# A change to a kernel

A Trainium2 kernel in raw Bass. Each change is traced through the code before it is run; then its result is given, and at the end why.

## The inputs

The reference program's inputs, by name, type and shape:

~~~text
L0_attn_x: float32 [8, 512, 128]
L0_attn_W_in: float32 [4, 128, 776]
L0_attn_conv_w: float32 [4, 512, 4]
L0_attn_conv_b: float32 [4, 512]
L0_attn_dt_bias: float32 [4, 8]
L0_attn_A_log: float32 [4, 8]
L0_attn_D: float32 [4, 8]
L0_attn_gate_norm_w: float32 [4, 256]
L0_attn_W_out: float32 [4, 256, 128]
L0_attn_block_norm_w: float32 [4, 128]
L0_attn_final_norm_w: float32 [128]
L0_ffn_norm_weight: float32 [128]
L0_ffn_router_w: float32 [8, 128]
L0_ffn_sw1: float32 [128, 512]
L0_ffn_sb1: float32 [512]
L0_ffn_sw2: float32 [512, 128]
L0_ffn_sb2: float32 [128]
L0_ffn_ew1: float32 [8, 128, 512]
L0_ffn_eb1: float32 [8, 512]
L0_ffn_ew2: float32 [8, 512, 128]
L0_ffn_eb2: float32 [8, 128]
L0_c: float32 [8, 128]
L0_wmod: float32 [128, 768]
~~~

## The kernel

This version passes the check below. Parts that the changes do not touch are left out, as marked.

~~~python
import concourse.bass as bass
from concourse import mybir
from contextlib import ExitStack
F32 = mybir.dt.float32
BF16 = mybir.dt.bfloat16
F32R = mybir.dt.float32r
ACT = mybir.ActivationFunctionType
ALU = mybir.AluOpType
AX = mybir.AxisListType
P = 128
NB, L, DM = 8, 512, 128
NL, DI, NH, HD, DS = 4, 256, 8, 32, 128
CH = 128
NC = L // CH
NE, HE = 8, 512
STEPS = NL * NB
EXPLN = "natural_log_exp_and_others"
C_WDT, C_BNW, C_CW, C_CB, C_DTB, C_NA, C_D, C_GW = 0, 32, 33, 49, 53, 54, 55, 57
NPAR = 60
NX = NE + 1
HT = HE // P
F_B1, F_B2, F_NW, F_FW, F_RW = 0, NX * HT, NX * HT + NX, NX * HT + NX + 1, NX * HT + NX + 2
NPAR2 = F_RW + NE
K_ID, K_MASK, K_SEL, K_SELX = 0, 128, 640, 1664
K_SELD, K_M1, K_M2, K_EPS5, K_EPS8, K_TRI = 1920, 1952, 1953, 1954, 1955, 1956
NCST = K_TRI + 64
W_COL = [DI, DI + P, 2 * DI, 2 * DI + DS, 0, P]
X0, X1, TB, TC = 0, 1, 2, 3
TURN_BANK = [4, 6, 7, 4]
def wait(eng, sem, value):
    if isinstance(value, int) and value <= 0:
        return
    eng.wait_ge(sem, value)
def build(nc, x, w_in, w_out, par, cst, c_t, wmod, par2, w1, w2, out):
    ctx = ExitStack()
    with ctx:
        scope = [ctx]
        def sb(name, cols, dt=F32, parts=P):
            return scope[0].enter_context(nc.sbuf_tensor(name, [parts, cols], dt))
        def sem(name):
            return ctx.enter_context(nc.semaphore(name))
        bank = [ctx.enter_context(nc.psum_tensor(f"bank{i}", [P, 512], F32)) for i in range(8)]
        h = sb("h", NB * L)
        xT = sb("xT", NB * L)
        PAR = sb("PAR", NL * NPAR)
        CST = sb("CST", NCST)
        MOD = sb("MOD", 48)
        ident = CST[:, K_ID:K_ID + P]
# ... lines 49 to 57 left out
        RAW = [sb(f"RAW{w}", NX * HE) for w in range(2)]
        scope[0] = ExitStack()
        WA = [sb(f"WA{t}", P) for t in range(6)]
        WDT = sb("WDT", 32)
# ... lines 62 to 76 left out
        E = [sb(f"E{g}", 512) for g in range(2)]
        M = [sb(f"M{i}", 512) for i in range(4)]
        S = [None] + [sb(f"S{c}", DI) for c in range(1, NC)]
# ... lines 80 to 82 left out
        ti = [sb(f"ti{t}", 384) for t in range(2)]
        y2 = [sb(f"y2_{t}", L) for t in range(2)]
        sqy = [sb(f"sqy{t}", L) for t in range(2)]
        lnY, rY, o_sb = sb("lnY", L), sb("rY", L), sb("o_sb", L)
        xin = sb("xin", NB * L)
        bst, mv, rstd, lnv = sb("bst", 32 * 6), sb("mv", 64), sb("rstd", 32), sb("lnv", 32)
        xn = sqy
        cT, cS, wm = sb("cT", NB), sb("cS", NB), sb("wm", 6 * DM)
        gsg = sb("gsg", 16)
        scope[0].close()
        scope[0] = ctx
        WH = [sb(f"WH{w}", NX * HE, F32R) for w in range(2)]
        WL = [sb(f"WL{w}", NX * HE, F32R) for w in range(2)]
# ... lines 96 to 103 left out
        C3 = sb("C3", P, BF16)
        CT = sb("CT", L, BF16, parts=32)
        es, eb, ec, acc, fo, ob = [RAW[1][:, t * L:(t + 1) * L] for t in range(6)]
        B2 = sb("B2", NX)
        nb1 = sb("nb1", NX)
        gaf = sb("gaf", NB)
        s_cst, s_x, s_par, s_mod = sem("cst_in"), sem("x_in"), sem("par_in"), sem("mod_in")
        const_v, const_p = sem("const_v"), sem("const_p")
        bn_v, rstd_a, xn_v, xt_mm, xt_ev = sem("bn_v"), sem("rstd_a"), sem("xn_v"), sem("xt_mm"), sem("xt_ev")
        cs_a, mod_mm, mod_v = sem("cs_a"), sem("mod_mm"), sem("mod_v")
        wa = [sem(f"wa{t}") for t in range(6)]
        zc_a = sem("zc_a")
        tap_v = [sem(f"tap{t}_v") for t in range(4)]
        s_wo, p4_in = sem("wo_in"), sem("p4_in")
        wdt_a, hup, sqh_a, ms_mm, rb_a, hn_v = sem("wdt_a"), sem("hup"), sem("sqh_a"), sem("ms_mm"), sem("rb_a"), sem("hn_v")
        dt_mm, pj_mm, silu_a, dtc_v, dta_a, tr_mm = sem("dt_mm"), sem("pj_mm"), sem("silu_a"), sem("dtc_v"), sem("dta_a"), sem("tr_mm")
        g_mm, t_mm, t_ev, d_mm, e_a, m_v, y_mm = sem("g_mm"), sem("t_mm"), sem("t_ev"), sem("d_mm"), sem("e_a"), sem("m_v"), sem("y_mm")
        px_p, st_mm, s_v, e2_mm, e2_a, yi_mm = sem("px_p"), sem("st_mm"), sem("s_v"), sem("e2_mm"), sem("e2_a"), sem("yi_mm")
        dx_v, fin_v, fin_p, wos_a = sem("dx_v"), sem("fin_v"), sem("fin_p"), sem("wos_a")
        sq_a, ss_mm, ry_a, out_mm, o_v = sem("sq_a"), sem("ss_mm"), sem("ry_a"), sem("out_mm"), sem("o_v")
        s_ffw, s_out = sem("ffw_in"), sem("out_done")
        wh_a, wl_v, c3_v = sem("wh_a"), sem("wl_v"), sem("c3_v")
        pa, pv, pm_mm = sem("prep_a"), sem("prep_v"), sem("prep_mm")
        u_mm, r_a, hi_v, lo_v, dn_mm = sem("u_mm"), sem("r_a"), sem("hi_v"), sem("lo_v"), sem("dn_mm")
        bc_mm, b2_v = sem("bc_mm"), sem("b2_v")
        cb_mm, eo_a, ec_v, acc_p, fo_v, ft_mm, ob_a = [sem(n) for n in ("cb_mm", "eo_a", "ec_v", "acc_p", "fo_v", "ft_mm", "ob_a")]
        def steps(eng, body):
            body(0, A=True, B=False, C=False, N=True)
            body(1, A=True, B=True, C=False, N=True)
            body(2, A=True, B=True, C=True, N=True)
            with eng.Fori(3, STEPS - 1) as k:
                body(k, A=True, B=True, C=True, N=True)
            body(STEPS - 1, A=True, B=True, C=True, N=False)
            body(STEPS, A=False, B=True, C=True, N=False)
            body(STEPS + 1, A=False, B=False, C=True, N=False)
        def blocks(eng, body):
            body(0, prep=True)
            body(1, prep=True)
            with eng.Fori(2, NB - 1) as b:
                body(b, prep=True)
            body(NB - 1, prep=False)
        block = ctx.enter_context(nc.Block())
        @block.sync
        def _(sp):
            def rows(src, at, n):
                return src[bass.ds(at, P * n)].rearrange("(p n) -> p n", n=n)
            sp.dma_start(CST[:, :], cst).then_inc(s_cst, 16)
            for q in range(4):
                sp.dma_start(xin[:, q * 1024:(q + 1) * 1024].rearrange("p (n d) -> p n d", d=DM),
                             x[q * 1024:(q + 1) * 1024, :].rearrange("(n p) d -> p n d", p=P)).then_inc(s_x, 16)
            sp.dma_start(cT[:, :], c_t).then_inc(s_mod, 16)
            sp.dma_start(wm[:, :], wmod).then_inc(s_mod, 16)
            sp.dma_start(PAR[:, :], par).then_inc(s_par, 16)
            for t in range(6):
                sp.dma_start(WA[t][:, :], rows(w_in, t * P * P, P)).then_inc(wa[t], 16)
            sp.dma_start(PAR2[:, :], par2).then_inc(s_ffw, 16)
            for w, src in enumerate((w1, w2)):
                sp.dma_start(RAW[w][:, :], src).then_inc(s_ffw, 16)
            def body(k, A, B, C, N):
                if B:
                    j = k - 1
                    at_j = sp.snap(j // NB * (2 * DM * P))
                    wait(sp, wos_a, 2 * j)
                    sp.dma_start(WO_raw[:, :], rows(w_out, at_j, 2 * DM)).then_inc(s_wo, 16)
                if N:
                    at = [sp.snap((k + 1) // NB * (6 * P * P) + t * P * P) for t in range(6)]
                for t in range(6):
                    if N:
                        wait(sp, pj_mm, 6 * k + t + 1)
                        sp.dma_start(WA[t][:, :], rows(w_in, at[t], P)).then_inc(wa[t], 16)
                if A:
                    if B:
                        wait(sp, e2_mm, 2 * k)
                    wait(sp, dtc_v, 11 * k + 9)
                    for c in range(NC):
                        sp.dma_start(P4[:, c * CH:(c + 1) * CH], p2[32 * c:32 * c + 32, :]).then_inc(p4_in, 16)
            steps(sp, body)
            sp.wait_ge(s_ffw, 48)
            def store(b):
                first_row = sp.snap(b * L)
                sp.wait_ge(ob_a, b + 1)
                sp.dma_start(out[bass.ds(first_row, L), :].rearrange("(s p) d -> p s d", p=P),
                             ob.rearrange("p (s d) -> p s d", s=4)).then_inc(s_out, 16)
            store(0)
            with sp.Fori(1, NB) as b:
                store(b)
            sp.wait_ge(s_out, 16 * NB)
        @block.tensor
        def _(pe):
            mm = nc.tensor.matmul
            pe.wait_ge(cs_a, 1)
            pe.wait_ge(s_mod, 32)
            for i in range(6):
                ins = mm(bank[4][:, 8 * i:8 * i + 8], wm[:, i * DM:(i + 1) * DM], cS[:, :], start=True, stop=True)
            ins.then_inc(mod_mm, 1)
            pe.wait_ge(s_cst, 16)
            def turn_input(b):
                for half, free in enumerate((hup, xt_ev)):
                    wait(pe, xn_v, 3 * b + 2 + half)
                    wait(pe, free, b)
                    for n in range(4):
                        ins = nc.tensor.transpose(bank[half][:, n * P:(n + 1) * P],
                                                  xn[half][:, n * P:(n + 1) * P], ident)
                    ins.then_inc(xt_mm, 1)
            turn_input(0)
            with pe.Fori(1, NB) as b:
                turn_input(b)
            def body(k, A, B, C, N):
                j, i2 = k - 1, k - 2
                if A:
                    wait(pe, hn_v, k + 1)
                    wait(pe, wdt_a, k + 1)
                    wait(pe, e2_a, 2 * j)
                    for c in range(NC):
                        ins = mm(bank[4][32 * c:32 * c + 32, 0:CH], WDT[:, :], hn[:, c * CH:(c + 1) * CH],
                                 start=True, stop=True, tile_position=(0, 32 * c))
                    ins.then_inc(dt_mm, 1)
                def project(t):
                    wait(pe, wa[t], 16 * (k + 1))
                    wait(pe, tap_v[t - 2], 4 * (k + 1))
                    mm(bank[t % 2][:, :], WA[t][:, :], hn[:, :], start=True, stop=True).then_inc(pj_mm, 1)
                def square_mean():
                    wait(pe, sq_a, 2 * (i2 + 1))
                    if B:
                        wait(pe, t_ev, 4 * j + 2)
                    else:
                        wait(pe, fin_v, 4 * (i2 + 1))
                    mm(bank[6][:, :], mean256[:, :], sqy[0][:, :], start=True, stop=False)
                    mm(bank[6][:, :], mean256[:, :], sqy[1][:, :], start=False, stop=True).then_inc(ss_mm, 1)
                def project_out():
                    wait(pe, wos_a, 2 * (i2 + 1))
                    if B:
                        wait(pe, t_ev, 4 * j + 3)
                    mm(bank[7][:, :], WO[:, 0:DM], y2[0][:, :], start=True, stop=False)
                    mm(bank[7][:, :], WO[:, DM:2 * DM], y2[1][:, :], start=False, stop=True).then_inc(out_mm, 1)
# ... lines 239 to 363 left out
            def project_early(n, t):
                wait(pe, wa[t], 16 * (n + 1))
                wait(pe, hn_v, n + 1)
                mm(bank[t][:, :], WA[t][:, :], hn[:, :], start=True, stop=True).then_inc(pj_mm, 1)
# ... lines 368 to 377 left out
            def square_mean(n):
                wait(pe, pa, 11 * n + 1)
                wait(pe, pv, 25 * n)
                mm(bank[7][:, :], mean128[:, :], sqf[:, :], start=True, stop=True).then_inc(pm_mm, 1)
            def mean(n):
                wait(pe, pv, 25 * n + 2)
                wait(pe, pa, 11 * n + 2)
                wait(pe, ob_a, n - 1)
                mm(bank[7][:, :], mean128[:, :], xT[:, bass.ds(n * L, L)], start=True, stop=True).then_inc(pm_mm, 1)
            def variance(n):
                wait(pe, pa, 11 * n + 4)
                mm(bank[7][:, :], mean128[:, :], sqf[:, :], start=True, stop=True).then_inc(pm_mm, 1)
            def square_mean_2(n):
                wait(pe, pa, 11 * n + 7)
                mm(bank[7][:, :], mean128[:, :], sqf[:, :], start=True, stop=True).then_inc(pm_mm, 1)
            def logits(n):
                wait(pe, pv, 25 * n + 6)
                for c in range(4):
                    ins = mm(bank[7][:, 8 * c:8 * c + 8], nT[:, c * P:(c + 1) * P], PAR2[:, F_RW:F_RW + NE],
                             start=True, stop=True)
                ins.then_inc(pm_mm, 1)
            def turn_weights(n):
                wait(pe, pv, 25 * n + 24)
                for c in range(4):
                    ins = nc.tensor.transpose(bank[7][:, :].bitcast(BF16)[0:32, c * P:(c + 1) * P],
                                              C3[:, 32 * c:32 * c + 32], idb[:, :])
                ins.then_inc(pm_mm, 1)
            NEXT = {7: square_mean, 13: mean, 18: variance, 26: square_mean_2, 31: logits}
            OWN = {4: turn_weights}
            def body_ff(b, prep):
                first = isinstance(b, int) and b == 0
                for e in range(NX):
                    q = b * NX + e
                    down = not (first and e == 0)
                    ep = (e - 1) % NX
                    for t in range(HT):
                        if e == 0 and t == 0:
                            wait(pe, pv, 25 * b + 7)
                            wait(pe, pa, 11 * b + 10)
                        if first and t == 0:
                            wait(pe, wl_v, 2 * e + 1)
                        if t < HT - 1:
                            wait(pe, r_a, 2 * (HT - 1) * (q - 1) + 2 * t + 2)
                        else:
                            wait(pe, lo_v, HT * q)
                        w = slice(e * HE + t * P, e * HE + (t + 1) * P)
                        nh = nH[:, bass.ds((b % 2) * L, L)]
                        nl = nL[:, bass.ds((b % 2) * L, L)]
                        mm(bank[t][:, :], WH[0][:, w], nh, start=True, stop=False)
                        mm(bank[t][:, :], WL[0][:, w], nh, start=False, stop=False)
                        mm(bank[t][:, :], WH[0][:, w], nl, start=False, stop=True).then_inc(u_mm, 1)
                        if down:
                            down_product(q - 1, ep, t, first)
# ... lines 431 to 444 left out
                        mm(bank[6][:, :], selb[0:32, (ep - 1) * P:ep * P], CT[:, :],
                           start=True, stop=True).then_inc(cb_mm, 1)
            def down_product(q, e, t, first):
                if t == 0:
                    wait(pe, eo_a, q if e == 0 else q - 1)
                    if first:
                        wait(pe, wl_v, 2 * e + 2)
                if t < HT - 1:
                    wait(pe, r_a, 2 * (HT - 1) * q + 2 * t + 1)
                else:
                    wait(pe, hi_v, q + 1)
                w = slice(e * HE + t * P, e * HE + (t + 1) * P)
                dst = bank[4 + e % 2]
                mm(dst[:, :], WH[1][:, w], hH[t][:, :], start=(t == 0), stop=False)
                mm(dst[:, :], WL[1][:, w], hH[t][:, :], start=False, stop=False)
                wait(pe, lo_v, HT * q + t + 1)
                mm(dst[:, :], WH[1][:, w], hL[t][:, :], start=False, stop=(t == HT - 1)).then_inc(dn_mm, 1)
            def turn_out(b):
                wait(pe, fo_v, b + 1)
                for c in range(4):
                    ins = nc.tensor.transpose(bank[7][:, c * P:(c + 1) * P], fo[:, c * P:(c + 1) * P], ident)
                ins.then_inc(ft_mm, 1)
            pe.wait_ge(s_ffw, 48)
            pe.wait_ge(fin_v, 4 * STEPS)
            pe.wait_ge(o_v, STEPS)
            for e in range(NX):
                ins = mm(bank[7][:, e:e + 1], RAW[1][:, e * HE + (HT - 1) * P:(e + 1) * HE],
                         PAR2[:, F_B1 + HT * e + HT - 1:F_B1 + HT * e + HT], start=True, stop=True)
            ins.then_inc(bc_mm, 1)
            pe.wait_ge(b2_v, 2)
            for piece in NEXT.values():
# ... lines 476 to 484 left out
        def _(act):
            f = nc.scalar.activation
            act.wait_ge(s_mod, 32)
            f(cS[:, :], cT[:, :], ACT.Silu).then_inc(cs_a, 1)
            nc.scalar.preload_act_table_set(EXPLN)
            act.wait_ge(s_par, 16)
            act.wait_ge(s_cst, 16)
            na = PAR[:, :].rearrange("p (l n) -> p l n", n=NPAR)[:, :, C_NA]
            f(na, na, ACT.Exp).then_inc(rstd_a, 1)
            act.wait_ge(bn_v, 64)
            f(lnv[:, :], mv[:, :].rearrange("p (n two) -> p n two", two=2)[:, :, 1], ACT.Ln, bias=eps5).then_inc(rstd_a, 1)
            act.wait_ge(rstd_a, 2)
            f(rstd[:, :], lnv[:, :], ACT.Exp, scale=-0.5).then_inc(rstd_a, 1)
            act.wait_ge(mod_v, 6)
            with act.Fori(0, NB) as b:
                hb = act.snap(b * L)
                act.wait_ge(xt_mm, 2 * b + 1)
                f(h[:, bass.ds(hb, L)], bank[0][:, :], ACT.Identity, scale=MOD[:, bass.ds(b + 8, 1)],
                  bias=MOD[:, bass.ds(b, 1)]).then_inc(hup, 1)
                act.wait_ge(xt_mm, 2 * b + 2)
                f(xT[:, bass.ds(hb, L)], bank[1][:, :], ACT.Copy).then_inc(xt_ev, 1)
            def norm_square(n):
                wait(act, dt_mm, n)
                f(WDT[:, :], PAR[:, bass.ds(n // NB * NPAR + C_WDT, 32)], ACT.Copy).then_inc(wdt_a, 1)
                wait(act, hup, n + 1)
                wait(act, ms_mm, n)
                f(sqh[:, :], h[:, bass.ds(n % NB * L, L)], ACT.Square).then_inc(sqh_a, 1)
            def norm_root(n):
                wait(act, ms_mm, n + 1)
                wait(act, hn_v, n)
                f(lnm[:, :], bank[0][:, :], ACT.Ln, bias=eps5).then_inc(rb_a, 1)
                wait(act, rb_a, 2 * n + 1)
                f(rB[:, :], lnm[:, :], ACT.Exp, scale=-0.5).then_inc(rb_a, 1)
            def body(k, A, B, C, N):
                j, i2 = k - 1, k - 2
                def decay_exp(i):
                    wait(act, d_mm, 8 * j + i + 1)
                    wait(act, m_v, 8 * j + i - 1)
                    f(E[i % 2][:, :], bank[2 + i % 2][:, :], ACT.Exp).then_inc(e_a, 1)
                def turned(c):
                    wait(act, t_mm, 4 * j + c + 1)
                    if c == 0:
                        wait(act, px_p, 7 * j)
                        wait(act, st_mm, 2 * j)
                    f(xtok[c][:, :], bank[TURN_BANK[c]][:, 0:384], ACT.Copy).then_inc(t_ev, 1)
                nc.scalar.preload_act_table_set(EXPLN)
                if A:
# ... lines 532 to 614 left out
            norm_square(0)
            norm_root(0)
            steps(act, body)
            act.wait_ge(s_ffw, 48)
            act.wait_ge(hup, NB + STEPS)
            act.wait_ge(fin_v, 4 * STEPS)
            for e in range(NX):
                for w in range(2):
                    cs = slice(e * HE, (e + 1) * HE)
                    f(WH[w][:, cs], RAW[w][:, cs], ACT.Copy).then_inc(wh_a, 1)
            def root(n, count, eps):
                f(lnf[:, :], bank[7][:, :], ACT.Ln, bias=eps).then_inc(pa, 1)
                wait(act, pa, 11 * n + count)
                f(rf[:, :], lnf[:, :], ACT.Exp, scale=-0.5).then_inc(pa, 1)
            def square_h(n):
                f(sqf[:, :], h[:, bass.ds(n * L, L)], ACT.Square).then_inc(pa, 1)
            def root_h(n):
                wait(act, pm_mm, 6 * n + 1)
                root(n, 2, eps5)
            def square_x(n):
                wait(act, pv, 25 * n + 3)
                f(sqf[:, :], nT[:, :], ACT.Square).then_inc(pa, 1)
            def root_x(n):
                wait(act, pm_mm, 6 * n + 3)
                root(n, 5, eps5)
            def square_m(n):
                wait(act, pv, 25 * n + 5)
                f(sqf[:, :], nT[:, :], ACT.Square).then_inc(pa, 1)
            def root_m(n):
                wait(act, pm_mm, 6 * n + 4)
                root(n, 8, eps8)
            def halve(n):
                wait(act, pv, 25 * n + 6)
                f(nH[:, bass.ds((n % 2) * L, L)], nT[:, :], ACT.Copy).then_inc(pa, 1)
            def exp_logits(n):
                wait(act, pm_mm, 6 * n + 5)
                f(pr[:, :], bank[7][:, 0:32], ACT.Exp, scale=-1.0).then_inc(pa, 1)
            NEXT = {2: square_h, 8: root_h, 16: square_x, 20: root_x, 24: square_m, 28: root_m, 30: halve, 33: exp_logits}
            def finish(q, e):
                wait(act, dn_mm, HT * (q + 1))
                f(es if e == 0 else eb, bank[4 + e % 2][:, :], ACT.Identity, bias=B2[:, e:e + 1]).then_inc(eo_a, 1)
            def body_ff(b, prep):
                first = isinstance(b, int) and b == 0
                for e in range(NX):
                    q = b * NX + e
                    for t in range(HT):
                        if t < HT - 1:
                            bias = PAR2[:, F_B1 + HT * e + t:F_B1 + HT * e + t + 1]
                            wait(act, u_mm, HT * q + t + 1)
                            wait(act, dn_mm, HT * (q - 1) + t + 1)
                            f(hH[t][:, :], bank[t][:, :], ACT.Relu, bias=bias).then_inc(r_a, 1)
                            wait(act, lo_v, HT * (q - 1) + t + 1)
                            f(hr[t], bank[t][:, :], ACT.Relu, bias=bias).then_inc(r_a, 1)
                        if prep and HT * e + t in NEXT:
                            NEXT[HT * e + t](b + 1)
# ... lines 670 to 680 left out
                            wait(act, ec_v, NE * b + ep - 1 if e > 0 else NE * b - 1)
                        finish(q - 1, ep)
            def copy_out(b):
                wait(act, ft_mm, b + 1)
                wait(act, s_out, 16 * b)
                f(ob, bank[7][:, :], ACT.Copy).then_inc(ob_a, 1)
            for piece in NEXT.values():
                piece(0)
            act.wait_ge(b2_v, 2)
            blocks(act, body_ff)
            wait(act, ec_v, NE * NB - 1)
            finish(NB * NX - 1, NX - 1)
            copy_out(NB - 1)
        @block.vector
        def _(dve):
            tt, ts, stt = nc.vector.tensor_tensor, nc.vector.tensor_scalar, nc.vector.scalar_tensor_tensor
            cp = nc.vector.tensor_copy
            nc.vector.memset(mean128[:, :], 1.0 / DM).then_inc(const_v, 1)
            nc.vector.memset(mean256[:, :], 1.0 / DI).then_inc(const_v, 1)
            nc.vector.memset(ones_row[:, :], 1.0).then_inc(const_v, 1)
            nc.vector.memset(onesb[:, :], 1.0).then_inc(const_v, 1)
            dve.wait_ge(s_cst, 16)
            cp(idb[:, :], ident).then_inc(const_v, 1)
            cp(maskb[:, :], CST[:, K_MASK:K_MASK + 512]).then_inc(const_v, 1)
            cp(selb[:, :], CST[:, K_SEL:K_SEL + 1024]).then_inc(const_v, 1)
            ts(nselb[:, :], CST[:, K_SEL:K_SEL + 1024], -1.0, None, ALU.mult).then_inc(const_v, 1)
            cp(selxb[:, :], CST[:, K_SELX:K_SELX + 256]).then_inc(const_v, 1)
            dve.wait_ge(s_x, 64)
            with dve.Fori(0, 32) as n:
                nc.vector.bn_stats(bst[:, bass.ds(n * 6, 6)], xin[:, bass.ds(n * P, P)]).then_inc(bn_v, 1)
            dve.wait_ge(bn_v, 32)
            for n in range(32):
                nc.vector.bn_aggr(mv[:, 2 * n:2 * n + 2], bst[:, 6 * n:6 * n + 6]).then_inc(bn_v, 1)
            dve.wait_ge(mod_mm, 1)
            dve.wait_ge(rstd_a, 1)
            cp(MOD[:, :], bank[4][:, 0:48]).then_inc(mod_v, 1)
            ts(PAR[:, :].rearrange("p (l n) -> p l n", n=NPAR)[:, :, C_NA],
               PAR[:, :].rearrange("p (l n) -> p l n", n=NPAR)[:, :, C_NA], -1.0, None, ALU.mult).then_inc(const_p, 1)
# ... lines 719 to 725 left out
            dve.wait_ge(mod_v, 4)
            tt(m3[:, :, 2, :], m3[:, :, 2, :], g2, ALU.mult).then_inc(mod_v, 1)
            dve.wait_ge(mod_v, 5)
            stt(out=m3[:, :, 2, :], in0=m3[:, :, 2, :], scalar=0.25, in1=g2, op0=ALU.max, op1=ALU.mult).then_inc(mod_v, 1)
            dve.wait_ge(rstd_a, 3)
            mvv = mv[:, :].rearrange("p (n two) -> p n two", two=2)
            def normalise(b):
                xb = xin[:, bass.ds(b * L, L)]
                xnv = xn[0][:, :].rearrange("p (n d) -> p n d", d=DM)
                mean = mv[:, bass.ds(b * 8, 8)].rearrange("p (n two) -> p n two", two=2)[:, :, 0:1].to_broadcast([P, 4, DM])
                rs = rstd[:, bass.ds(b * 4, 4)].unsqueeze(2).to_broadcast([P, 4, DM])
                wait(dve, xt_mm, 2 * b)
                tt(xnv, xb.rearrange("p (n d) -> p n d", d=DM), mean, ALU.subtract).then_inc(xn_v, 1)
                wait(dve, xn_v, 3 * b + 1)
                tt(xnv, xnv, rs, ALU.mult).then_inc(xn_v, 1)
                cp(xn[1][:, :], xb).then_inc(xn_v, 1)
            normalise(0)
            with dve.Fori(1, NB) as b:
                normalise(b)
            def body(k, A, B, C, N):
                j, i2 = k - 1, k - 2
                if A:
                    pk = dve.snap(k // NB * NPAR)
                    wait(dve, dt_mm, k + 1)
                    ts(u[:, :], bank[4][:, 0:CH], PAR[:, bass.ds(pk + C_DTB, 1)], None, ALU.add).then_inc(dtc_v, 1)
                def tap(t, s):
                    cw = pk + C_CW + 4 * t
                    src = bank[t % 2]
                    if s == 0:
                        wait(dve, pj_mm, 6 * k + t + 1)
                        wait(dve, silu_a, 6 * (k - 1) + t + 1)
                        ts(cv[t][:, :], src[:, :], PAR[:, bass.ds(cw + 3, 1)], PAR[:, bass.ds(pk + C_CB + t, 1)],
                           ALU.mult, ALU.add).then_inc(tap_v[t], 1)
                    else:
                        wait(dve, tap_v[t], 4 * k + s)
                        stt(out=cv[t][:, s:L], in0=src[:, 0:L - s], scalar=PAR[:, bass.ds(cw + 3 - s, 1)],
                            in1=cv[t][:, s:L], op0=ALU.mult, op1=ALU.add).then_inc(tap_v[t], 1)
                def apply_decay(i):
                    c = i // 2
                    wait(dve, e_a, 8 * j + i + 1)
                    if i == 0:
                        wait(dve, g_mm, j + 1)
                    wait(dve, y_mm, 4 * j + c - 1)
                    tt(M[i % 4][:, :].rearrange("p (n t) -> p n t", n=4),
                       E[i % 2][:, :].rearrange("p (n t) -> p n t", n=4),
                       bank[5][:, c * CH:(c + 1) * CH].unsqueeze(1).to_broadcast([P, 4, CH]),
                       ALU.mult).then_inc(m_v, 1)
                def through(t):
                    wait(dve, silu_a, 6 * j + 1 + t)
                    wait(dve, fin_p, 4 * j - 2 + 2 * t)
                    ts(yt[t][:, :], xbc[t][:, :], PAR[:, bass.ds(pj + C_D + t, 1)], None, ALU.mult).then_inc(dx_v, 1)
                def softplus():
                    wait(dve, dta_a, 6 * k + 3)
                    wait(dve, tr_mm, k)
                    stt(out=dt_[:, :], in0=u[:, :], scalar=0.0, in1=ln1[:, :], op0=ALU.max, op1=ALU.add).then_inc(dtc_v, 1)
                def step_decay():
                    wait(dve, dtc_v, 11 * k + 2)
                    ts(dA[:, :], dt_[:, :], PAR[:, bass.ds(pk + C_NA, 1)], None, ALU.mult).then_inc(dtc_v, 1)
                def running_sum():
                    wait(dve, dtc_v, 11 * k + 3)
                    nc.vector.tensor_tensor_scan(cum[:, :], ones_row[:, :], dA[:, :], 0.0, ALU.mult, ALU.add).then_inc(dtc_v, 1)
                def part_0():
                    wait(dve, dtc_v, 11 * k + 4)
                    cp(p0[:, :], cum[:, :]).then_inc(dtc_v, 1)
                def rest_1():
                    wait(dve, dtc_v, 11 * k + 5)
                    stt(out=r1[:, :], in0=p0[:, :], scalar=CST[:, K_M1:K_M1 + 1], in1=cum[:, :],
                        op0=ALU.mult, op1=ALU.add).then_inc(dtc_v, 1)
                def part_1():
                    wait(dve, dtc_v, 11 * k + 6)
                    cp(p1[:, :], r1[:, :]).then_inc(dtc_v, 1)
                def rest_2():
                    wait(dve, dtc_v, 11 * k + 7)
                    stt(out=r2[:, :], in0=p1[:, :], scalar=CST[:, K_M2:K_M2 + 1], in1=r1[:, :],
                        op0=ALU.mult, op1=ALU.add).then_inc(dtc_v, 1)
                def part_2():
                    wait(dve, dtc_v, 11 * k + 8)
                    wait(dve, p4_in, 64 * k)
                    cp(p2[:, :], r2[:, :]).then_inc(dtc_v, 1)
                def decay_to_end():
                    wait(dve, dta_a, 6 * k + 4)
                    tt(wdec[:, :], dt_[:, :], ecs[:, :], ALU.mult).then_inc(dtc_v, 1)
                def chunk_decay():
                    wait(dve, dtc_v, 11 * k + 9)
                    ts(spend[:, :], CST[:, K_SELD:K_SELD + 32], p2[:, CH - 1:CH], None, ALU.mult).then_inc(dtc_v, 1)
                def scale_out():
                    wait(dve, out_mm, i2 + 1)
                    wait(dve, ry_a, 2 * i2 + 2)
                    wait(dve, hup, NB + i2)
                    tt(o_sb[:, :], bank[7][:, :], rY[:, :], ALU.mult).then_inc(o_v, 1)
# ... lines 816 to 894 left out
            def norm_apply(n):
                wait(dve, rb_a, 2 * n + 2)
                wait(dve, pj_mm, 6 * n)
                stt(out=hn[:, :], in0=h[:, bass.ds(n % NB * L, L)], scalar=PAR[:, bass.ds(n // NB * NPAR + C_BNW, 1)],
                    in1=rB[:, :], op0=ALU.mult, op1=ALU.mult).then_inc(hn_v, 1)
# ... lines 900 to 910 left out
            def v(ins, n=0, own=None):
                ins.then_inc(pv, 1)
                if own:
                    wait(dve, pv, 25 * n + own)
            def four(t):
                return t[:, :].rearrange("p (s e) -> p s e", s=4)
            def pairs(t):
                return t[:, :].rearrange("p (s e f) -> p s e f", s=4, e=NE)
            def add_mamba(n):
                xb = xT[:, bass.ds(n * L, L)]
                wait(dve, pa, 11 * n + 3)
                wait(dve, pv, 25 * n - 18)
                v(stt(out=nT[:, :], in0=h[:, bass.ds(n * L, L)], scalar=gaf[:, bass.ds(n, 1)], in1=rf[:, :],
                      op0=ALU.mult, op1=ALU.mult), n, 1)
                v(tt(xb, nT[:, :], xb, ALU.add), n, 2)
            def centre(n):
                wait(dve, pm_mm, 6 * n + 2)
                v(tt(nT[:, :], xT[:, bass.ds(n * L, L)], bank[7][:, :], ALU.subtract))
            def modulate(n):
                wait(dve, pa, 11 * n + 6)
                v(tt(nT[:, :], nT[:, :], rf[:, :], ALU.mult), n, 4)
                v(ts(nT[:, :], nT[:, :], MOD[:, bass.ds(n + 32, 1)], MOD[:, bass.ds(n + 24, 1)], ALU.mult, ALU.add))
            def scale(n):
                wait(dve, pa, 11 * n + 9)
                v(stt(out=nT[:, :], in0=nT[:, :], scalar=PAR2[:, F_NW:F_NW + 1], in1=rf[:, :], op0=ALU.mult, op1=ALU.mult))
            def halve(n):
                par = bass.ds((n % 2) * L, L)
                wait(dve, pa, 11 * n + 10)
                v(tt(nL[:, par], nT[:, :], nH[:, par].bitcast(F32), ALU.subtract))
            def sigmoid(n):
                wait(dve, pa, 11 * n + 11)
                v(ts(prx[:, :], pr[:, :], 1.0, None, ALU.add), n, 8)
                v(nc.vector.reciprocal(pm[:, :], prx[:, :]), n, 9)
            def rank(n):
                inner, outer = four(pm).unsqueeze(2).to_broadcast([P, 4, NE, NE]), four(pm).unsqueeze(3).to_broadcast([P, 4, NE, NE])
                tri = CST[:, K_TRI:K_TRI + 64].rearrange("p (e f) -> p e f", e=NE).unsqueeze(1).to_broadcast([P, 4, NE, NE])
                v(tt(pairs(cgt), inner, outer, ALU.is_gt))
                v(tt(pairs(ceq), inner, outer, ALU.is_equal), n, 11)
                v(tt(pairs(ceq), pairs(ceq), tri, ALU.mult), n, 12)
            def rank_2(n):
                v(tt(cgt[:, :], cgt[:, :], ceq[:, :], ALU.add), n, 13)
                v(nc.vector.tensor_reduce(rnk[:, :], cgt[:, :].rearrange("p (q f) -> p q f", f=NE), AX.X, ALU.add), n, 14)
            def routing(n):
                v(stt(out=pm[:, :], in0=rnk[:, :], scalar=1.5, in1=pm[:, :], op0=ALU.is_lt, op1=ALU.mult), n, 15)
                v(nc.vector.tensor_reduce(csum[:, :], four(pm), AX.X, ALU.add), n, 16)
                v(ts(csum[:, :], csum[:, :], 1e-6, None, ALU.add), n, 17)
                v(nc.vector.reciprocal(csum[:, :], csum[:, :]), n, 18)
                v(tt(four(cmb), four(pm), csum[:, :].unsqueeze(2).to_broadcast([P, 4, NE]), ALU.mult), n, 19)
            def parts(n):
                c3 = C3[:, :].rearrange("p (s q e) -> p s q e", s=4, q=4)
                wait(dve, pm_mm, 6 * n)
                v(cp(c3[:, :, 0, :], four(cmb)), n, 20)
                v(tt(four(cr), four(cmb), c3[:, :, 0, :], ALU.subtract), n, 21)
                v(cp(c3[:, :, 1, :], four(cr)), n, 22)
                v(tt(four(cr), four(cr), c3[:, :, 1, :], ALU.subtract), n, 23)
                v(cp(c3[:, :, 2, :], four(cr)))
            def weights_in(n):
                wait(dve, pm_mm, 6 * n + 6)
                wait(dve, cb_mm, NE * n)
                v(cp(CT[:, :], bank[7][:, :].bitcast(BF16)[0:32, 0:L]))
            NEXT = {9: add_mamba, 14: centre, 22: modulate, 29: scale, 31: halve, 33: sigmoid, 34: rank, 35: rank_2}
            OWN = {0: routing, 1: parts, 5: weights_in}
            def weigh(q, b, e):
                count = NE * b + e
                wait(dve, cb_mm, count)
                wait(dve, eo_a, q + 1)
                wait(dve, acc_p, count - 1)
                tt(ec, bank[6][:, :], eb, ALU.mult).then_inc(ec_v, 1)
            def finish(b):
                wait(dve, acc_p, NE * (b + 1))
                wait(dve, ft_mm, b)
                stt(out=fo, in0=acc, scalar=MOD[:, bass.ds(b + 40, 1)], in1=xT[:, bass.ds(b * L, L)],
                    op0=ALU.mult, op1=ALU.add).then_inc(fo_v, 1)
            def body_ff(b, prep):
                first = isinstance(b, int) and b == 0
                for e in range(NX):
                    q = b * NX + e
                    for t in range(HT):
                        if t < HT - 1:
                            wait(dve, r_a, 2 * (HT - 1) * q + 2 * t + 2)
                            wait(dve, dn_mm, HT * (q - 1) + t + 1)
                            tt(hL[t][:, :], hr[t], hH[t][:, :].bitcast(F32), ALU.subtract).then_inc(lo_v, 1)
                        else:
                            neg = nb1[:, e:e + 1]
# ... lines 995 to 998 left out
                            stt(out=hL[t][:, :], in0=bank[t][:, :], scalar=neg, in1=hH[t][:, :].bitcast(F32),
                                op0=ALU.max, op1=ALU.subtract).then_inc(lo_v, 1)
                        if t == 0:
                            if e > 2:
# ... lines 1003 to 1007 left out
                            elif e == 2 and not first:
                                finish(b - 1)
                        if prep and HT * e + t in NEXT:
                            NEXT[HT * e + t](b + 1)
                        if HT * e + t in OWN:
                            OWN[HT * e + t](b)
            for e in range(NX):
                for w in range(2):
                    cs = slice(e * HE, (e + 1) * HE)
                    wait(dve, wh_a, 2 * e + w + 1)
                    tt(WL[w][:, cs], RAW[w][:, cs], WH[w][:, cs].bitcast(F32), ALU.subtract).then_inc(wl_v, 1)
            for piece in NEXT.values():
                piece(0)
            blocks(dve, body_ff)
            weigh(NB * NX - 2, NB - 1, NE - 1)
            weigh(NB * NX - 1, NB - 1, NE)
            finish(NB - 1)
        @block.gpsimd
        def _(pool):
            tt = nc.gpsimd.tensor_tensor
            def body(k, A, B, C, N):
                j, i2 = k - 1, k - 2
                if B:
                    wait(pool, dta_a, 6 * j + 5)
                    for c in range(NC):
                        xv = xtok[c][:, 0:DI].rearrange("p (h d) -> p h d", h=NH)
                        wait(pool, t_ev, 4 * j + c + 1)
                        wait(pool, y_mm, 4 * j - 3 + c)
                        tt(dtx[c][:, :].rearrange("p (h d) -> p h d", h=NH), xv,
                           DTW[:, 32 * c:32 * c + NH].unsqueeze(2).to_broadcast([P, NH, HD]), ALU.mult).then_inc(px_p, 1)
                        if c < NC - 1:
                            if c == 0:
                                wait(pool, st_mm, 2 * j)
                            tt(xw[c][:, :].rearrange("p (h d) -> p h d", h=NH), xv,
                               DTW[:, P + 32 * c:P + 32 * c + NH].unsqueeze(2).to_broadcast([P, NH, HD]),
                               ALU.mult).then_inc(px_p, 1)
                if C:
                    hb = h[:, bass.ds(i2 % NB * L, L)]
                    wait(pool, o_v, i2 + 1)
                    tt(hb, hb, o_sb[:, :], ALU.add).then_inc(hup, 1)
                if B:
                    for t in range(2):
                        wait(pool, fin_v, 4 * j + 3 + t)
                        tt(yt[t][:, 128:512], yt[t][:, 128:512], ti[t][:, :], ALU.add).then_inc(fin_p, 1)
                        wait(pool, fin_p, 4 * j + 1 + 2 * t)
                        wait(pool, silu_a, 6 * j + 5 + t)
                        wait(pool, out_mm, j)
                        tt(y2[t][:, :], yt[t][:, :], zs[:, bass.ds((j % 2) * 2 * L + t * L, L)], ALU.mult).then_inc(fin_p, 1)
            steps(pool, body)
            def add_expert(e, b):
                wait(pool, ec_v, NE * b + e)
                if e == 1:
                    wait(pool, eo_a, NX * b + 1)
                    wait(pool, fo_v, b)
                    tt(acc, es, ec, ALU.add).then_inc(acc_p, 1)
                else:
                    wait(pool, acc_p, NE * b + e - 1)
                    tt(acc, acc, ec, ALU.add).then_inc(acc_p, 1)
            for e in range(1, NX):
                add_expert(e, 0)
            with pool.Fori(1, NB) as b:
                for e in range(1, NX):
                    add_expert(e, b)
def constants():
# ... lines 1072 to 1075 left out
    c[:, K_MASK:K_MASK + 512] = np.tile(np.where(t >= p, 0.0, -1e30), (1, 4))
# ... lines 1077 to 1118 left out
def projection(v):
    import numpy as np
    return np.stack([v["L0_attn_W_in"][:, :, c:c + P] for c in W_COL], axis=1).reshape(-1)
def kernel(**inputs):
# ... lines 1123 to 1141 left out
    args = [nc.dram_tensor(n, a.shape, mybir.dt.from_np(a.dtype), kind="ExternalInput").ap() for n, a in arrays.items()]
    out = nc.dram_tensor("out", (NB * L, DM), F32, kind="ExternalOutput").ap()
# ... lines 1144 to 1147 left out
~~~

## The check

Each version is built for the chip and then run in the instruction-level simulator with its race detector on. The run must end, and the outputs must be finite and agree with the reference within bounds. A version can fail by a data race, a semaphore race, a deadlock, NaN or inf, wrong values, a read of memory that it has not written, or a refusal by the build. The simulator fills memory that was never written with NaN and refuses most reads of bytes that still belong to an earlier tile.

## Change 1, to the kernel above

~~~diff
--- before.py
+++ after.py
@@ -86,7 +86,7 @@
         lnY, rY, o_sb = sb("lnY", L), sb("rY", L), sb("o_sb", L)
         xin = sb("xin", NB * L)
         bst, mv, rstd, lnv = sb("bst", 32 * 6), sb("mv", 64), sb("rstd", 32), sb("lnv", 32)
-        xn = sqy
+        xn = sqy + y2
         cT, cS, wm = sb("cT", NB), sb("cS", NB), sb("wm", 6 * DM)
         gsg = sb("gsg", 16)
         scope[0].close()
@@ -122,7 +122,7 @@
         dx_v, fin_v, fin_p, wos_a = sem("dx_v"), sem("fin_v"), sem("fin_p"), sem("wos_a")
         sq_a, ss_mm, ry_a, out_mm, o_v = sem("sq_a"), sem("ss_mm"), sem("ry_a"), sem("out_mm"), sem("o_v")
         s_ffw, s_out = sem("ffw_in"), sem("out_done")
-        wh_a, wl_v, c3_v = sem("wh_a"), sem("wl_v"), sem("c3_v")
+        wh_a, wl_v, wl_p, c3_v = sem("wh_a"), sem("wl_v"), sem("wl_p"), sem("c3_v")
         pa, pv, pm_mm = sem("prep_a"), sem("prep_v"), sem("prep_mm")
         u_mm, r_a, hi_v, lo_v, dn_mm = sem("u_mm"), sem("r_a"), sem("hi_v"), sem("lo_v"), sem("dn_mm")
         bc_mm, b2_v = sem("bc_mm"), sem("b2_v")
@@ -147,12 +147,15 @@
         def _(sp):
             def rows(src, at, n):
                 return src[bass.ds(at, P * n)].rearrange("(p n) -> p n", n=n)
-            sp.dma_start(CST[:, :], cst).then_inc(s_cst, 16)
-            for q in range(4):
+            def load_input(q):
                 sp.dma_start(xin[:, q * 1024:(q + 1) * 1024].rearrange("p (n d) -> p n d", d=DM),
                              x[q * 1024:(q + 1) * 1024, :].rearrange("(n p) d -> p n d", p=P)).then_inc(s_x, 16)
+            load_input(0)
+            sp.dma_start(CST[:, :], cst).then_inc(s_cst, 16)
             sp.dma_start(cT[:, :], c_t).then_inc(s_mod, 16)
             sp.dma_start(wm[:, :], wmod).then_inc(s_mod, 16)
+            for q in range(1, 4):
+                load_input(q)
             sp.dma_start(PAR[:, :], par).then_inc(s_par, 16)
             for t in range(6):
                 sp.dma_start(WA[t][:, :], rows(w_in, t * P * P, P)).then_inc(wa[t], 16)
@@ -197,17 +200,19 @@
                 ins = mm(bank[4][:, 8 * i:8 * i + 8], wm[:, i * DM:(i + 1) * DM], cS[:, :], start=True, stop=True)
             ins.then_inc(mod_mm, 1)
             pe.wait_ge(s_cst, 16)
-            def turn_input(b):
+            def turn_input(b, odd):
                 for half, free in enumerate((hup, xt_ev)):
                     wait(pe, xn_v, 3 * b + 2 + half)
-                    wait(pe, free, b)
+                    wait(pe, free, b - 1)
                     for n in range(4):
-                        ins = nc.tensor.transpose(bank[half][:, n * P:(n + 1) * P],
-                                                  xn[half][:, n * P:(n + 1) * P], ident)
+                        ins = nc.tensor.transpose(bank[2 * odd + half][:, n * P:(n + 1) * P],
+                                                  xn[2 * odd + half][:, n * P:(n + 1) * P], ident)
                     ins.then_inc(xt_mm, 1)
-            turn_input(0)
-            with pe.Fori(1, NB) as b:
-                turn_input(b)
+            turn_input(0, 0)
+            turn_input(1, 1)
+            with pe.Fori(1, NB // 2) as i:
+                turn_input(2 * i, 0)
+                turn_input(2 * i + 1, 1)
             def body(k, A, B, C, N):
                 j, i2 = k - 1, k - 2
                 if A:
@@ -415,7 +420,7 @@
                             wait(pe, pv, 25 * b + 7)
                             wait(pe, pa, 11 * b + 10)
                         if first and t == 0:
-                            wait(pe, wl_v, 2 * e + 1)
+                            wait(pe, wl_v, e + 1)
                         if t < HT - 1:
                             wait(pe, r_a, 2 * (HT - 1) * (q - 1) + 2 * t + 2)
                         else:
@@ -448,7 +453,7 @@
                 if t == 0:
                     wait(pe, eo_a, q if e == 0 else q - 1)
                     if first:
-                        wait(pe, wl_v, 2 * e + 2)
+                        wait(pe, wl_p, e + 1)
                 if t < HT - 1:
                     wait(pe, r_a, 2 * (HT - 1) * q + 2 * t + 1)
                 else:
@@ -496,13 +501,15 @@
             act.wait_ge(rstd_a, 2)
             f(rstd[:, :], lnv[:, :], ACT.Exp, scale=-0.5).then_inc(rstd_a, 1)
             act.wait_ge(mod_v, 6)
-            with act.Fori(0, NB) as b:
-                hb = act.snap(b * L)
-                act.wait_ge(xt_mm, 2 * b + 1)
-                f(h[:, bass.ds(hb, L)], bank[0][:, :], ACT.Identity, scale=MOD[:, bass.ds(b + 8, 1)],
-                  bias=MOD[:, bass.ds(b, 1)]).then_inc(hup, 1)
-                act.wait_ge(xt_mm, 2 * b + 2)
-                f(xT[:, bass.ds(hb, L)], bank[1][:, :], ACT.Copy).then_inc(xt_ev, 1)
+            with act.Fori(0, NB // 2) as i:
+                for odd in range(2):
+                    b = 2 * i + odd
+                    hb = act.snap(b * L)
+                    act.wait_ge(xt_mm, 2 * b + 1)
+                    f(h[:, bass.ds(hb, L)], bank[2 * odd][:, :], ACT.Identity, scale=MOD[:, bass.ds(b + 8, 1)],
+                      bias=MOD[:, bass.ds(b, 1)]).then_inc(hup, 1)
+                    act.wait_ge(xt_mm, 2 * b + 2)
+                    f(xT[:, bass.ds(hb, L)], bank[2 * odd + 1][:, :], ACT.Copy).then_inc(xt_ev, 1)
             def norm_square(n):
                 wait(act, dt_mm, n)
                 f(WDT[:, :], PAR[:, bass.ds(n // NB * NPAR + C_WDT, 32)], ACT.Copy).then_inc(wdt_a, 1)
@@ -618,7 +625,7 @@
             act.wait_ge(s_ffw, 48)
             act.wait_ge(hup, NB + STEPS)
             act.wait_ge(fin_v, 4 * STEPS)
-            for e in range(NX):
+            def split(e):
                 for w in range(2):
                     cs = slice(e * HE, (e + 1) * HE)
                     f(WH[w][:, cs], RAW[w][:, cs], ACT.Copy).then_inc(wh_a, 1)
@@ -684,8 +691,10 @@
                 wait(act, ft_mm, b + 1)
                 wait(act, s_out, 16 * b)
                 f(ob, bank[7][:, :], ACT.Copy).then_inc(ob_a, 1)
-            for piece in NEXT.values():
+            for e, piece in enumerate(NEXT.values()):
                 piece(0)
+                split(e)
+            split(NX - 1)
             act.wait_ge(b2_v, 2)
             blocks(act, body_ff)
             wait(act, ec_v, NE * NB - 1)
@@ -705,9 +714,10 @@
             cp(selb[:, :], CST[:, K_SEL:K_SEL + 1024]).then_inc(const_v, 1)
             ts(nselb[:, :], CST[:, K_SEL:K_SEL + 1024], -1.0, None, ALU.mult).then_inc(const_v, 1)
             cp(selxb[:, :], CST[:, K_SELX:K_SELX + 256]).then_inc(const_v, 1)
-            dve.wait_ge(s_x, 64)
-            with dve.Fori(0, 32) as n:
-                nc.vector.bn_stats(bst[:, bass.ds(n * 6, 6)], xin[:, bass.ds(n * P, P)]).then_inc(bn_v, 1)
+            with dve.Fori(0, 4) as q:
+                dve.wait_ge(s_x, 16 * q + 16)
+                for n in range(8):
+                    nc.vector.bn_stats(bst[:, bass.ds(q * 48 + 6 * n, 6)], xin[:, bass.ds(q * 1024 + n * P, P)]).then_inc(bn_v, 1)
             dve.wait_ge(bn_v, 32)
             for n in range(32):
                 nc.vector.bn_aggr(mv[:, 2 * n:2 * n + 2], bst[:, 6 * n:6 * n + 6]).then_inc(bn_v, 1)
@@ -729,19 +739,21 @@
             stt(out=m3[:, :, 2, :], in0=m3[:, :, 2, :], scalar=0.25, in1=g2, op0=ALU.max, op1=ALU.mult).then_inc(mod_v, 1)
             dve.wait_ge(rstd_a, 3)
             mvv = mv[:, :].rearrange("p (n two) -> p n two", two=2)
-            def normalise(b):
+            def normalise(b, odd):
                 xb = xin[:, bass.ds(b * L, L)]
-                xnv = xn[0][:, :].rearrange("p (n d) -> p n d", d=DM)
+                xnv = xn[2 * odd][:, :].rearrange("p (n d) -> p n d", d=DM)
                 mean = mv[:, bass.ds(b * 8, 8)].rearrange("p (n two) -> p n two", two=2)[:, :, 0:1].to_broadcast([P, 4, DM])
                 rs = rstd[:, bass.ds(b * 4, 4)].unsqueeze(2).to_broadcast([P, 4, DM])
-                wait(dve, xt_mm, 2 * b)
+                wait(dve, xt_mm, 2 * b - 2)
                 tt(xnv, xb.rearrange("p (n d) -> p n d", d=DM), mean, ALU.subtract).then_inc(xn_v, 1)
                 wait(dve, xn_v, 3 * b + 1)
                 tt(xnv, xnv, rs, ALU.mult).then_inc(xn_v, 1)
-                cp(xn[1][:, :], xb).then_inc(xn_v, 1)
-            normalise(0)
-            with dve.Fori(1, NB) as b:
-                normalise(b)
+                cp(xn[2 * odd + 1][:, :], xb).then_inc(xn_v, 1)
+            normalise(0, 0)
+            normalise(1, 1)
+            with dve.Fori(1, NB // 2) as i:
+                normalise(2 * i, 0)
+                normalise(2 * i + 1, 1)
             def body(k, A, B, C, N):
                 j, i2 = k - 1, k - 2
                 if A:
@@ -1011,13 +1023,14 @@
                             NEXT[HT * e + t](b + 1)
                         if HT * e + t in OWN:
                             OWN[HT * e + t](b)
-            for e in range(NX):
-                for w in range(2):
-                    cs = slice(e * HE, (e + 1) * HE)
-                    wait(dve, wh_a, 2 * e + w + 1)
-                    tt(WL[w][:, cs], RAW[w][:, cs], WH[w][:, cs].bitcast(F32), ALU.subtract).then_inc(wl_v, 1)
-            for piece in NEXT.values():
+            def split(e):
+                cs = slice(e * HE, (e + 1) * HE)
+                wait(dve, wh_a, 2 * e + 1)
+                tt(WL[0][:, cs], RAW[0][:, cs], WH[0][:, cs].bitcast(F32), ALU.subtract).then_inc(wl_v, 1)
+            for e, piece in enumerate(NEXT.values()):
                 piece(0)
+                split(e)
+            split(NX - 1)
             blocks(dve, body_ff)
             weigh(NB * NX - 2, NB - 1, NE - 1)
             weigh(NB * NX - 1, NB - 1, NE)
@@ -1054,6 +1067,10 @@
                         wait(pool, out_mm, j)
                         tt(y2[t][:, :], yt[t][:, :], zs[:, bass.ds((j % 2) * 2 * L + t * L, L)], ALU.mult).then_inc(fin_p, 1)
             steps(pool, body)
+            for e in range(NX):
+                cs = slice(e * HE, (e + 1) * HE)
+                wait(pool, wh_a, 2 * e + 2)
+                tt(WL[1][:, cs], RAW[1][:, cs], WH[1][:, cs].bitcast(F32), ALU.subtract).then_inc(wl_p, 1)
             def add_expert(e, b):
                 wait(pool, ec_v, NE * b + e)
                 if e == 1:
~~~

### Trace

1. The hunks in order:
 - `xn = sqy + y2`: four staging tiles instead of two.
 - New semaphore `wl_p`.
 - SP: `load_input(0)`, then CST, `cT`, `wm`, then `load_input(1..3)`, all four loads on `s_x`.
 - PE `turn_input(b, odd)`: banks `2*odd + half`, waits `free` at `b - 1`.
 - PE `body_ff`: `wl_v` at `e + 1`. `down_product`: `wl_p` at `e + 1`.
 - ACT: evacuates banks 0..3. `split(e)` is interleaved with the pieces.
 - DVE: `bn_stats` in four quarters, waiting `s_x` at `16 * q + 16`. `normalise(b, odd)` on four tiles. `split` does only `WL[0]`.
 - Pool: `WL[1]`, incrementing `wl_p`.

2. Staging tiles: `xn[2]`, `xn[3]` are `y2[0]`, `y2[1]`, each [128, 512]. Does `normalise(2, 0)` overwrite `xn[0]` while block 0 is being transposed? It waits `xt_mm` at 2*2-2 = 2, which is both halves of block 0. For b=3 the wait is 4, both halves of block 1, and for b=7 it is 12, both halves of block 5. For b=0 and 1 the values are -2 and 0, skipped by `wait`, and nothing earlier used the tiles. The count `xn_v` 3b+1 is the subtract and 3b+2, 3b+3 feed the two PE halves. This closes.

3. Banks in `turn_input`: block 2 writes banks 0 and 1 after `hup` 1 and `xt_ev` 1, the evacuations of block 0. Block 7 waits for 6, block 5's evacuations. ACT's `2 * odd` and `2 * odd + 1` match PE. Later step use of banks 2 and 3 follows `hn_v` 1, which depends on `rb_a` and `sqh_a`, ACT instructions queued behind the last copy. ScalarE is strict FIFO, so that chain holds. The left-out part of PE's body may add waits and is not needed. `y2` is written by Pool only after `fin_v`, far behind the transposes.

4. Interleaved splits: can ACT and DVE lock? DVE piece 0 needs `pa` 3, from ACT piece 1, behind ACT split 0 and needing only `pm_mm` 1. DVE split 0 needs `wh_a` 1, given already. DVE centre gives `pv` 3, which ACT piece 2 needs. ACT splits 2 and 3 follow, and `pa` 6 from ACT piece 3 releases DVE modulate. `pv` 5 releases ACT piece 4, `pa` 9 from piece 5 releases DVE scale, `pv` 6 releases ACT halve. Each DVE `split(e)` wants `wh_a` 2e+1, and ACT's piece e needs only DVE pieces with lower index. The last, `split(8)`, wants 17 of 18. No cycle.

5. `WL[1]` on Pool: SBUF operands only, with the same output dtype that DVE wrote. Pool waits `wh_a` 2e+2, the second copy of expert e. ACT reaches those copies after `hup` NB+STEPS and `fin_v` 4*STEPS, so the step buffers underneath are finished with. PE's `wl_v` e+1 now counts one increment per expert and is right for `WL[0]`.

6. Expert 8: its `down_product` runs at b=1, e=0 with `first` false, so nothing waits `wl_p` 9. Is `WL[1]` slice 8 ordered? DVE `weigh` for count 2 waits `acc_p` 1. Pool issues that add after all nine splits, and its cores are FIFO, so its completion covers them. PE later waits on `lo_v` from DVE behind that weigh, so the read is ordered. The exact weigh call sits in left-out lines, yet every count from 2 up must wait `acc_p`.

7. Overlays on `RAW[1]`: `ec` is slice 2, which Pool reads for `wl_p` 3. The first weigh is at e=3, t=0 at the earliest, behind `wait(dve, dn_mm, HT * (q - 1) + t + 1)` = 9. Product 9 is `down_product(2, 2, 0)`, which waited `wl_p` 3. `es` and `eb` follow `dn_mm` 4 and 8, hence `wl_p` 1 and 2. `acc` is written by Pool itself. These close. The definition of `hr` is left out. PE's `pv` 7 at b=0 comes after DVE splits 0 to 3; beyond that it is not judged.

8. Input loads: `load_input(q)` does `.then_inc(s_x, 16)` for q = 0..3, and SP has no wait between the issues. All four can be in flight. The old consumer waited `s_x` at 64, the full total, which only all four can produce. The new loop waits 16, 32, 48, 64 and then reads quarter q of `xin`. Is 16 reached only by load 0?
 The Trainium skill's DMA page states that each of up to 16 engines posts its own +1 when its share lands, that DMAs on one queue do not complete in FIFO order, and that two in-flight DMAs sharing a semaphore let a wait for 16·(k+1) pass early.

9. By hand: twelve engines finish load 0 (12) while four of those have also finished their share of load 1 (+4). `s_x` is 16, the wait at q=0 passes, and `bn_stats` reads `xin[:, 0:1024]` while shares of load 0 are missing. The same holds at 32 and 48; only 64 is sound. Does the placement of CST, `cT` and `wm` between load 0 and the others close it? They are issued without any SP wait, so they are mere delay. Does another semaphore order it? DVE has waited `s_cst` 16 before this loop, but CST's completion says nothing of load 0's on every engine, and no load is gated by it. Nothing closes it.

10. Other partial waits on DMA counts: `wa[t]` has its next load gated by `pj_mm`. `s_wo` is gated by `wos_a`. `p4_in` is waited at multiples of 64, a full group, with the next group gated. `s_mod` is waited at 32 and `s_ffw` at 48, both totals. The `s_x` waits are the only ones that increments of different in-flight DMAs can meet.

11. Weighing: double staging, the bank pairs, the splits and the Pool share are all ordered. The fault is `dve.wait_ge(s_x, 16 * q + 16)` over four ungated loads on one semaphore. It exists on every schedule as a wait that different increments can satisfy, and is met at the start of the run. The consequent unordered read of `xin` is the secondary form. The forecast is a semaphore race.

Verdict before the run: it fails with a semaphore race (chance of passing: 7 in 100).

### Result

The version failed with a semaphore race.

~~~text
SemaphoreRace: DVE (I-7571) waits for semaphore $101 x_in >= 32, which can be met by SP (I-56) (incremented it to 32) and also by SP (I-58) (incremented it to 64): on hardware the wait may pass after either.
~~~

## Trying a fix

Steps 8 and 9 found this fault. The message's `x_in` is `s_x`: DVE I-7571 waits for 32, and SP's I-56 and I-58 are ungated increments that bring it to 32 and to 64. Each load needs its own semaphore, as `wa[t]` has, which keeps the early start by quarters.

~~~diff
--- before.py
+++ after.py
@@ -108,5 +108,6 @@
         nb1 = sb("nb1", NX)
         gaf = sb("gaf", NB)
-        s_cst, s_x, s_par, s_mod = sem("cst_in"), sem("x_in"), sem("par_in"), sem("mod_in")
+        s_cst, s_par, s_mod = sem("cst_in"), sem("par_in"), sem("mod_in")
+        s_x = [sem(f"x_in{q}") for q in range(4)]
         const_v, const_p = sem("const_v"), sem("const_p")
         bn_v, rstd_a, xn_v, xt_mm, xt_ev = sem("bn_v"), sem("rstd_a"), sem("xn_v"), sem("xt_mm"), sem("xt_ev")
@@ -150,5 +151,5 @@
             def load_input(q):
                 sp.dma_start(xin[:, q * 1024:(q + 1) * 1024].rearrange("p (n d) -> p n d", d=DM),
-                             x[q * 1024:(q + 1) * 1024, :].rearrange("(n p) d -> p n d", p=P)).then_inc(s_x, 16)
+                             x[q * 1024:(q + 1) * 1024, :].rearrange("(n p) d -> p n d", p=P)).then_inc(s_x[q], 16)
             load_input(0)
             sp.dma_start(CST[:, :], cst).then_inc(s_cst, 16)
@@ -715,6 +716,6 @@
             ts(nselb[:, :], CST[:, K_SEL:K_SEL + 1024], -1.0, None, ALU.mult).then_inc(const_v, 1)
             cp(selxb[:, :], CST[:, K_SELX:K_SELX + 256]).then_inc(const_v, 1)
-            with dve.Fori(0, 4) as q:
-                dve.wait_ge(s_x, 16 * q + 16)
+            for q in range(4):
+                dve.wait_ge(s_x[q], 16)
                 for n in range(8):
                     nc.vector.bn_stats(bst[:, bass.ds(q * 48 + 6 * n, 6)], xin[:, bass.ds(q * 1024 + n * P, P)]).then_inc(bn_v, 1)
~~~

Each semaphore now receives 16 from exactly one load, so a wait for 16 means that this load's quarter of `xin` has landed. The Python loop keeps the same 32 `bn_stats` and `bn_v` counts. Three more semaphores leave the total below the 256 on the core, of which some are reserved. The remaining risk is a second fault hidden by the first: the interleaved splits may meet buffers defined in lines left out, such as `hr`, or a left-out line may use `s_x`. Chance of passing: 83 in 100.

The patched version failed with a data race.

~~~text
RaceCondition: Single-core race (core 0)
WRITE(RAW1) without proper synchronization with prior op READ(RAW1) which is Pool instruction #393, but this WRITE is only synchronized with Pool instructions through #392.
Prior Instruction I-7300 :  PL TensorTensor wait:S[wh_a]>=8 out=[dt.float32r@WL1_set+1536:[[4608, 128], [1, 512]]] in=[dt.float32@RAW1_set+1536:[[4608, 128], [1, 512]], dt.float32@WH1_set+1536:[[4608, 128], [1, 512]]] op=AluOpType.subtract  update:S[wl_p]++1
Current Instruction I-7313 :  PL TensorTensor wait:S[eo_a]>=1 out=[dt.float32@RAW1_set+1536:[[4608, 128], [1, 512]]] in=[dt.float32@RAW1_set:[[4608, 128], [1, 512]], dt.float32@RAW1_set+1024:[[4608, 128], [1, 512]]] op=AluOpType.add  update:S[acc_p]++1
~~~

### A second try, on top of the first

The first fault is gone: the run gets past `s_x` and shows one that it hid. `acc` is `RAW[1]` slice 3, columns 1536 to 2047. Pool I-7300, #393, reads it for `WL[1]` at `wh_a` 8 and gives `wl_p` 4. Pool I-7313, the first `add_expert`, writes it. Step 7 let queue order settle this, but a Pool operation needs a wait on the earlier one. Its order reaches only #392, which is `wl_p` 3: `ec_v` 1 follows `dn_mm`, hence `down_product(2, 2, 0)`. The change set it off by moving the split to Pool. Pool must see its own `wl_p` before the adds. Waiting for all `NX` gives `acc` its order; `fo` on slice 4, `ob` on slice 5 and PE's read of `WL[1]` slice 8, which no `wl_p` wait covers, are ordered through `acc_p`, since the adds are issued after all nine splits.

~~~diff
--- before.py
+++ after.py
@@ -1073,4 +1073,5 @@
                 wait(pool, wh_a, 2 * e + 2)
                 tt(WL[1][:, cs], RAW[1][:, cs], WH[1][:, cs].bitcast(F32), ALU.subtract).then_inc(wl_p, 1)
+            pool.wait_ge(wl_p, NX)
             def add_expert(e, b):
                 wait(pool, ec_v, NE * b + e)
~~~

Nine splits give `wl_p` 9, so the wait is met exactly and puts every Pool read of `RAW[1]` before the first write of `acc`. It cannot lock: ACT reaches all 18 copies without needing an add. `es`, `eb` and `ec` are already ordered by `dn_mm` behind `wl_p` 1 to 3. What remains is a later fault, likely only in left-out lines such as those around `weigh`. Chance of passing: 89 in 100.

The patched version passed the check.

The run confirms both cures together: `s_x[q]` ties each wait to one load, and `wl_p` 9 orders the first write of `acc`. The second run had already shown the first cure alone. The patched version was not run on a chip. Only overlap of Pool's last splits with its first add is given up; quarters, banks and splits stay. That `ec_v` 1 follows `dn_mm` rests on a left-out `weigh` call, though #392 fits.

## Why change 1 failed

Unless the waiting engine already knows, from another wait, the increments that meet it, a wait for a partial count names one DMA only if every increment that it does not count is ordered after the wait, or after the increments that it counts. The Trainium skill's DMA page gives the rule: engines post their +1 separately, and each in-flight slot needs its own semaphore. The kernel before the change waited for 64, the total, which no partial set reaches. A chip would be exposed too: `bn_stats` may read bytes of `xin` that have not landed (chip not run).

The second fault has its own rule. On Pool the check counts an earlier operation of the same engine as finished only where a chain of waits leads back to its increment or to a later one, or behind an explicit drain. The Trainium skill's GPSIMD page agrees in this: completion gates what waits on the instruction's semaphore, and does not hold back the next Pool instruction. That page also has each core serve its own 16 partitions, one instruction after the other. The split and the add both start at partition 0, so the core that writes a byte of `acc` is the one that read it before. A chip is therefore not shown to meet this second fault: the second try's words that a Pool operation needs a wait on the earlier one hold here for the check. Before the change DVE made these reads of `RAW[1]`, each with a `wl_v` increment, and Pool's first add came behind DVE's `ec_v`, far past them. With the splits on Pool that link was gone for slice 3.

The trace in hindsight. Steps 8 and 9 decided the first failure. One claim in step 9 is too strong, that CST's completion says nothing of load 0. By the DMA page an engine's semaphore write lands only after all its earlier writes, and two 128-partition copies each use all 16 engines. CST is issued after load 0, so the `s_cst` wait at 16 covers load 0, and the hand case at q=0 does not arise by that page. The waits at 32 and 48 have no such cover, so the forecast stands.

Step 7 closed `acc` because Pool writes it itself, and step 11 called the Pool share ordered; the second run refutes both. Step 7 also left out `fo` and `ob`, which lie on slices 4 and 5. Step 6 leaned on Pool's queue order too, but for a wait by DVE on a later Pool increment, which no run judged by itself, and on a left-out `weigh` call; in the patched version the wait for `wl_p` 9 also stands before every add, and `acc_p` carries that order. Recounted: `xt_mm` 12 for b = 7, `wh_a` 17 of 18, and product 9 behind `wl_p` 3 all hold. `hr`, left open in step 7, raised no fault in the run that passed. Step 10's claim about the `s_x` waits holds for the printed waits; left-out lines could not be counted.

To carry over. When one wait for the total of several in-flight DMAs is split into partial waits, check that each partial count can come from only one DMA. If nothing orders the later loads' increments after the wait or after the increments that it counts, give each load its own semaphore. When work moves to another engine, recheck every later write to the buffers it reads, those of that same engine included: for the check, queue order between two Pool operations does not replace a wait or an explicit drain.
